# A change to a kernel

A Trainium2 kernel in raw Bass. Each change is traced through the code before it is run; then its result is given, and at the end why.

## The inputs

From the reference program:

~~~python
kernel_name = 'mk_decoder_preln_d1_seqx_r4_8a4c88'
~~~

The reference program's inputs, by name, type and shape:

~~~text
x: float32 [4, 1024, 256]
ctx_1024: float32 [4, 154, 256]
L0_attn_W_in: float32 [256, 1024]
L0_attn_conv_w: float32 [512, 4]
L0_attn_conv_b: float32 [512]
L0_attn_W_x: float32 [512, 32]
L0_attn_W_dt: float32 [512, 512]
L0_attn_b_dt: float32 [512]
L0_attn_A_log: float32 [512, 16]
L0_attn_D: float32 [512]
L0_attn_W_out: float32 [512, 256]
L0_xattn_hW: float32 [256, 256]
L0_xattn_hb: float32 [256]
L0_xattn_cW: float32 [256, 256]
L0_xattn_cb: float32 [256]
L0_xattn_qW: float32 [256, 256]
L0_xattn_qb: float32 [256]
L0_xattn_kW: float32 [256, 256]
L0_xattn_kb: float32 [256]
L0_xattn_vW: float32 [256, 256]
L0_xattn_vb: float32 [256]
L0_xattn_oW: float32 [256, 256]
L0_xattn_ob: float32 [256]
L0_ffn_norm_weight: float32 [256]
L0_ffn_gate_weight: bfloat16 [8, 256]
L0_ffn_gate_bias: bfloat16 [8]
L0_ffn_mlp1_weight: bfloat16 [8, 512, 256]
L0_ffn_mlp1_bias: bfloat16 [8, 512]
L0_ffn_mlp2_weight: bfloat16 [8, 256, 256]
L0_ffn_mlp2_bias: bfloat16 [8, 256]
~~~

## The kernel

This version passes the check below. Parts that the changes do not touch are left out, as marked.

~~~python
from contextlib import ExitStack
import concourse.bass as bass
from concourse import mybir
F32 = mybir.dt.float32
BF16 = mybir.dt.bfloat16
U32 = mybir.dt.uint32
ACT = mybir.ActivationFunctionType
ALU = mybir.AluOpType
AX_X = mybir.AxisListType.X
P = 128
HALF = 512
EPS = 1e-5
LIMIT = 7.0
ALPHA = 1.702
STEP_CAP = 30.0
def decoder_layer(nc, t, out):
    B, S, D = t["x"].shape
    DI = t["W_dt"].shape[0]
    N = t["A_log"].shape[1]
    KTAPS = t["conv_w"].shape[1]
    PAD = KTAPS - 1
    E = t["gate_wT"].shape[1]
    I = t["mlp2_wT"].shape[1]
    LK = t["ctxT"].shape[1] // B
    DK, CT, TT = D // P, DI // P, S // P
    NH = S // HALF
    TH = TT // NH
    KEYS = LK // 2
    ALLK = B * LK
    assert NH == 2 and DK == 2 and I == 2 * P and LK % 2 == 0 and KEYS <= P and E * NH == N
    bd = nc.dram_tensor("b_rows", (B * N, S), F32, kind="Internal").ap()
    combd = nc.dram_tensor("combine_rows", (B * E, S), F32, kind="Internal").ap()
# ... lines 33 to 38 stand in the diff
    with ExitStack() as ctx:
        def sb(name, shape, dt=F32):
            return ctx.enter_context(nc.sbuf_tensor(name, shape, dt))
        def sem(name):
            return ctx.enter_context(nc.semaphore(name))
        w_in = sb("w_in", [P, DK, 2 * DI])
        w_dt = sb("w_dt", [P, CT, DI])
        w_out = sb("w_out", [P, CT, D])
# ... lines 47 to 51 left out
        w2 = sb("w2", [P, E * 2 * D])
        bias1 = sb("bias1", [P, E * 4])
# ... lines 54 to 61 left out
        ident = sb("ident", [P, P])
# ... lines 63 to 66 left out
        shift = sb("shift", [P, 3])
        xt = sb("xt", [P, TT, D])
# ... lines 69 to 72 left out
        dtu = sb("dtu", [P, CT, S])
        b_bc = sb("b_bc", [P, NH, HALF])
        c_tok = sb("c_tok", [P, TT, N])
        stage = sb("stage", [P, TT, DI])
# ... lines 77 to 79 left out
        work = sb("work", [P, 10240])
        wbc = sb("wbc", [P, 2, HALF])
# ... lines 82 to 85 left out
        ssq = sb("ssq", [P, TT])
        mx = sb("mx", [P, TT])
# ... lines 88 to 99 stand in the diff
        TANH_AT = 8192
        NORM_AT = TANH_AT - 8 * TT
        stats = work[:, NORM_AT:NORM_AT + 6 * TT].rearrange("p (a n) -> p a n", n=6)
        mv = work[:, NORM_AT + 6 * TT:TANH_AT].rearrange("p (a n) -> p a n", n=2)
# ... lines 104 to 148 left out
        ps = ctx.enter_context(nc.psum_tensor("ps", [P, 8, HALF], F32))
# ... lines 150 to 156 left out
        act_scaled = sem("act_scaled")
# ... lines 158 to 160 left out
        fold_stored = sem("fold_stored")
        kv_loaded = sem("kv_loaded")
# ... lines 163 to 168 stand in the diff
        comb_stored = sem("comb_stored")
        b_loaded = [sem("b_loaded0"), sem("b_loaded1")]
        wbc_loaded = [sem("wbc_loaded0"), sem("wbc_loaded1")]
# ... lines 172 to 187 left out
        dtu_ready = [sem("dtu_ready_first"), sem("dtu_ready_last")]
        exp_ready = sem("exp_ready")
        dbu_ready = sem("dbu_ready")
        scan_done = sem("scan_done")
        hT_ready = sem("hT_ready")
        hT_used = sem("hT_used")
        p1_ready = sem("p1_ready")
        g_ready = sem("g_ready")
        l_ready = sem("l_ready")
        t_ready = sem("t_ready")
        neg_ready = sem("neg_ready")
        lin_ready = sem("lin_ready")
        u_ready = sem("u_ready")
        a_ready = sem("a_ready")
        aw_ready = sem("aw_ready")
        p2_ready = sem("p2_ready")
# ... lines 204 to 210 left out
        x16_ready = sem("x16_ready")
# ... lines 212 to 217 left out
        halves = range(NH)
        def x_jobs(tiles):
            return [("X", d, c) for d in tiles for c in halves]
        steps = [("S", d, c) for c in halves for d in range(CT)]
        BATCH = CT * NH - 3
# ... lines 223 to 257 left out
            def wait_taken(self, eng, job):
                by_dve = job in self.taken[1]
                eng.wait_ge(dve_freed if by_dve else act_freed,
                            self.before[1 + by_dve] + self.taken[by_dve].index(job) + 1)
# ... lines 262 to 279 left out
        def wait_apart(eng, sem, value):
            eng.wait_ge(sem, value)
            eng.sem_inc(passed, 1)
# ... lines 283 to 289 left out
        KCH = ALLK // 2
        assert KCH <= HALF
# ... lines 292 to 313 stand in the diff
            phases(phase_between(0))
            loop(0, None)
            with eng.Fori(1, B) as b:
# ... lines 317 to 321 left out
        def _(sp):
            def load_x(b, dst, loaded):
                for c in halves:
                    sp.dma_start(dst[:, c * TH:(c + 1) * TH, :],
                                 x_rows[bass.ds(b * S + c * HALF, HALF), :].rearrange("(a p) d -> p a d", p=P)
                                 ).then_inc(loaded[c], 16)
# ... lines 328 to 339 left out
            sp.dma_start(w1[:, :].rearrange("p (e k f) -> p e k f", e=E, k=DK),
                         t["mlp1_wT"].rearrange("e (k p) f -> p e k f", p=P)).then_inc(w_late, 16)
            sp.dma_start(bias1_raw[:, :], t["mlp1_bT"]).then_inc(w_late, 16)
            sp.dma_start(bias2_raw[32:32 + E, :], t["mlp2_b"]).then_inc(w_late, 16)
# ... lines 344 to 350 stand in the diff
                         vo_all.rearrange("p (b f) -> p b f", b=B)).then_inc(fold_stored, 16)
            sp.dma_start(k_rowd.rearrange("b (o f) -> o b f", o=1), k_row.rearrange("o (b f) -> o b f", b=B)
                         ).then_inc(fold_stored, 16)
# ... lines 354 to 359 stand in the diff
                    load_x(b, xn_a, x_in)
                if r is not None:
                    ph.wait_taken(sp, ("V", TT - 1, 0))
                    sp.dma_start(x2d[bass.ds(r * S, S), :].rearrange("(a p) d -> p a d", p=P),
                                 xt[:, :, :]).then_inc(x2_stored, 16)
                if b is not None:
# ... lines 366 to 369 left out
                    sp.dma_start(rows[0:1, 0:LK], k_rowd[bass.ds(b, 1), :]).then_inc(kv_loaded, 16)
                    ph.wait_taken(sp, ("B", 0, NH - 1))
# ... lines 372 to 380 stand in the diff
                if b is not None:
                    wait_apart(sp, b_stored, b * 16 + 16)
            def loop(b, bp):
# ... lines 384 to 394 left out
                def loads(hf, first, last):
# ... lines 396 to 409 stand in the diff
                                             ).then_inc(wbc_loaded[par], 16)
                loads(0, 0, ITS)
# ... lines 412 to 420 left out
            sp.sem_inc(out_stored, STORE_CREDIT)
            over_rows(sp, phases, loop)
            sp.wait_ge(out_stored, B * 2 * 16 + STORE_CREDIT)
# ... lines 424 to 430 stand in the diff
            pool.memset(ones, 1.0).then_inc(consts, 1)
            pool.memset(minus_half[:, :], -0.5).then_inc(consts, 1)
            pool.iota(iota[:, 0, :], [[1, E]], base=0, channel_multiplier=0,
# ... lines 434 to 438 left out
            pool.tensor_copy(ident16[:, :], ident[:, :]).then_inc(consts, 1)
            def norm_scale(n, row, c):
                tiles = slice(c * TH, (c + 1) * TH)
                pool.wait_ge(ve_ready[n], row * NH + c + 1)
                pool.tensor_tensor(rstd[:, tiles], ve[:, tiles], minus_half[:, tiles], ALU.pow
                                   ).then_inc(rstd_ready[n], 1)
            def phases(ph):
                r, b = ph.c_row, ph.a_row
                if r is not None:
                    for c in halves:
                        for d in range(CT // 2):
                            ph.wait_taken(pool, ("Y", d, c))
                            cols = slice(c * HALF, (c + 1) * HALF)
                            pool.tensor_tensor(xc[:, d, cols], xc[:, d, cols], dt[:, d, cols],
                                               ALU.mult).then_inc(gated[0], 1)
# ... lines 454 to 460 left out
                if b is not None:
                    ph.wait_mm(pool, ("T2" if r is not None else "T", DK - 1, NH - 1))
                    pool.sem_inc(passed, 1)
                    pool.memset(stage[:, :, :], 0.0).then_inc(y_zeroed, 1)
# ... lines 465 to 468 left out
                if b is not None:
                    for job in steps[0:BATCH]:
                        _, d, c = job
                        ph.wait_taken(pool, job)
                        cols = slice(c * HALF, (c + 1) * HALF)
# ... lines 474 to 507 stand in the diff
            act.sem_inc(g_ready, 1)
            act.sem_inc(l_ready, 1)
# ... lines 510 to 519 left out
            def scale_weights():
                act.wait_ge(w_early, 4 * 16)
                act.activation(a_neg[:, :], a_log, ACT.Exp).then_inc(act_scaled, 1)
                act.wait_ge(act_scaled, 1)
                act.activation(a_neg[:, :], a_neg[:, :], ACT.Copy, scale=-1.0).then_inc(act_scaled, 1)
                act.activation(w_out[:, :, :], w_out[:, :, :], ACT.Copy, scale=0.5).then_inc(act_scaled, 1)
# ... lines 526 to 551 left out
            def phases(ph):
# ... lines 553 to 639 left out
                if r is not None:
                    act.wait_ge(gap_ready, r + 1)
                    act.activation(tw[:, 1, :], tw[:, 0, :], ACT.Exp).then_inc(gap_exp, 1)
# ... lines 643 to 649 left out
                if b is not None:
                    soft_exps(range(5, BATCH))
                    soft_logs(range(BATCH))
                    soft_exps(range(BATCH, CT * NH))
                    soft_logs(range(BATCH, CT * NH))
# ... lines 655 to 715 stand in the diff
            links = {"a": 0, "c": 0}
            LINKS_A, LINKS_C = 4, 21
            def link(ph, kind, ins):
                row, per_row = (ph.a_row, LINKS_A) if kind == "a" else (ph.c_row, LINKS_C)
                n = links[kind] % per_row + 1
                links[kind] += 1
                ins.then_inc(chain[kind], 1)
# ... lines 723 to 729 stand in the diff
                tiles = range(c * TH, (c + 1) * TH)
# ... lines 731 to 740 left out
            def norm_apply(ph, n, src, dst, done, c):
                dve.wait_ge(rstd_ready[n], (ph.a_row if n == 0 else ph.c_row) * NH + c + 1)
                for a in range(c * TH, (c + 1) * TH):
                    dve.tensor_scalar(dst[:, a, :], src[:, a, :], mv[:, a, 0:1], rstd[:, a:a + 1],
                                      ALU.subtract, ALU.mult).then_inc(done, 1)
            def phases(ph):
                r, b = ph.c_row, ph.a_row
                def convolve(d):
                    ph.wait_mm(dve, ("X", d, NH - 1))
# ... lines 750 to 767 left out
                def step(i):
                    _, d, c = steps[i]
                    dve.wait_ge(soft_ready, b * CT * NH + i + 1)
                    dve.scalar_tensor_tensor(dt[:, d, c * HALF:(c + 1) * HALF], ph.bank(steps[i]),
                                             chan[:, 1, d:d + 1], soft[:, i, :],
                                             ALU.add, ALU.max).then_inc(dve_freed, 1)
# ... lines 774 to 898 left out
            def route(ph):
# ... lines 900 to 908 left out
                dve.tensor_tensor(tw[:, 0, :], m8[:, :, 1], m8[:, :, 0], ALU.subtract).then_inc(gap_ready, 1)
# ... lines 910 to 921 left out
                for n in range(2):
                    ins = dve.tensor_tensor(eq[:, n, :, :], eq[:, n, :, :],
                                            tw[:, 2 + n, :].rearrange("p (a o) -> p a o", o=1).broadcast_to([P, TT, E]),
                                            ALU.mult)
# ... lines 926 to 944 stand in the diff
                        dve.tensor_copy(mix[:, last_half], ps[:, 7, :]).then_inc(mix_taken, 1)
                    elif part == 2:
                        dve.wait_ge(mix_taken, bp * 2 + hf + 2)
                        dve.tensor_tensor(mix[:, :], mix[:, :], flat16, ALU.add).then_inc(mix_added, 1)
                    elif part == 3:
                        dve.wait_ge(mix_added, bp * 2 + hf + 1)
                        dve.tensor_tensor(flat[:, first_half], mix[:, first_half], flat[:, first_half], ALU.add)
# ... lines 952 to 1003 stand in the diff
            over_rows(dve, phases, loop)
# ... lines 1005 to 1011 stand in the diff
                for i, (what, k, c) in enumerate(fold_jobs):
                    bank = ps[:, (FOLD_BANK + i) % 8, :]
# ... lines 1014 to 1033 left out
                    for n, (left, right) in enumerate(pairs):
                        dst = bank[0:left.shape[1], 0:right.shape[1]]
                        mm = pe.matmul(dst, left, right, start=(n == 0), stop=(n == len(pairs) - 1))
                    mm.then_inc(fold_ready, 1)
            def product(bank, pairs):
                for n, (left, right) in enumerate(pairs):
                    mm = pe.matmul(bank, left, right, start=(n == 0), stop=(n == len(pairs) - 1))
                return mm
            def transposes(ph, job, src, idn):
                _, k, c = job
                ph.wait_bank(pe, job)
                for a in range(TH):
                    mm = pe.transpose(ph.bank(job)[:, a * P:(a + 1) * P], src[:, c * TH + a, k * P:(k + 1) * P],
                                      idn[:, :])
                mm.then_inc(mm_ready, 1)
            def phases(ph):
# ... lines 1050 to 1058 left out
                else:
                    ph.wait_taken(pe, ("B", 0, NH - 1) if r is None else ("CT", 0, NH - 1))
                    ph.wait_taken(pe, steps[5])
# ... lines 1062 to 1069 stand in the diff
                if job == ("Y", 2, 0):
                    pe.wait_ge(mix_taken, r * 2 + 1)
                transposes(ph, job, stage, ident)
            def job_o(ph, r, b, job):
                a = job[1]
# ... lines 1075 to 1080 stand in the diff
                                               for d in range(CT)]).then_inc(mm_ready, 1)
            def job_t(ph, r, b, job):
                pe.wait_ge(xn_a_ready, b * TT + (job[2] + 1) * TH)
                transposes(ph, job, xn_a, ident)
            def job_x(ph, r, b, job):
                _, d, c = job
# ... lines 1087 to 1104 left out
            def job_pt(ph, r, b, job):
                _, k, c = job
                pe.wait_ge(probs_ready, r * TT + (c + 1) * TH)
                ph.wait_bank(pe, job)
                for a in range(TH):
                    mm = pe.transpose(ph.bank(job)[0:KEYS, a * P:(a + 1) * P],
# ... lines 1111 to 1134 left out
            def job_c(ph, r, b, job):
# ... lines 1136 to 1138 left out
                for a in range(TT):
                    mm = pe.transpose(ph.bank(job)[:, a * 2 * N:(a + 1) * 2 * N], bc_sb[:, a * P:(a + 1) * P],
                                      ident[0:2 * N, 0:2 * N])
                mm.then_inc(mm_ready, 1)
            def job_s(ph, r, b, job):
                _, d, c = job
# ... lines 1145 to 1147 left out
            def job_n(ph, r, b, job):
                _, k, c = job
# ... lines 1150 to 1152 left out
                for a in range(TH):
                    mm = pe.transpose(bank[:, a * P:(a + 1) * P], nf[:, c * TH + a, k * P:(k + 1) * P],
                                      ident16[:, :])
                mm.then_inc(mm_ready, 1)
            def job_g(ph, r, b, job):
                pe.wait_ge(w_late, 7 * 16)
                ph.wait_bank(pe, job)
                ph.wait_taken(pe, ("N", DK - 1, NH - 1))
                for a in range(TT):
                    mm = product(ph.bank(job)[:, a * E:(a + 1) * E],
                                 [(nfT[:, k, a * P:(a + 1) * P], gate_w[:, k, :]) for k in range(DK)])
                mm.then_inc(mm_ready, 1)
            def job_ct(ph, r, b, job):
                c = job[2]
                if b is None and c == 0:
                    up_products(r, 0, 0, 0, 0)
                pe.wait_ge(comb_ready, r + 1)
                ph.wait_bank(pe, job)
# ... lines 1171 to 1181 stand in the diff
                    mm.then_inc(p1_ready, 1)
# ... lines 1183 to 1194 stand in the diff
                    for a in range(TH):
# ... lines 1196 to 1235 stand in the diff
    import numpy as np
    from concourse.bass_utils import run_bass_kernel_spmd
    v = {name: np.asarray(a) for name, a in inputs.items()}
    attn, cross, ffn = "L0_attn_", "L0_xattn_", "L0_ffn_"
    E, I2, D = v[ffn + "mlp1_weight"].shape
# ... lines 1241 to 1263 left out
~~~

## The check

Each version is built for the chip and then run in the instruction-level simulator with its race detector on. The run must end, and the outputs must be finite and agree with the reference within bounds. A version can fail by a data race, a semaphore race, a deadlock, NaN or inf, wrong values, a read of memory that it has not written, or a refusal by the build. The simulator fills memory that was never written with NaN and refuses most reads of bytes that still belong to an earlier tile. The race detector takes semaphore waits and drains, with what follows from them, as order. Queue order serves between TensorE's matmuls and transposes, except in the row-tile case below; on another engine it does not order a compute instruction's write after an earlier compute instruction's read, whatever the distance. It also counts as data races, when nothing orders them, two engines on one PSUM bank and 32-partition quadrant, reads included; two matmuls from different row tiles of one tiling mode into one bank and quadrant; and two Pool instructions in which different Q7 cores both read or both write the same 16 partitions, the cores being counted from each operand's start partition. A wait on an engine's compute instruction covers its earlier compute instructions. Most reads of SBUF or PSUM bytes last written under another tensor's name are refused, padding included.

## Change 1, to the kernel above

~~~diff
--- before.py
+++ after.py
@@ -33,6 +33,7 @@
     kqd = nc.dram_tensor("kq_rows", (B * P, DK * LK), F32, kind="Internal").ap()
     vod = nc.dram_tensor("vo_rows", (B * KEYS, 2 * D), F32, kind="Internal").ap()
     k_rowd = nc.dram_tensor("key_bias_rows", (B, LK), F32, kind="Internal").ap()
+    w_outd = nc.dram_tensor("halved_w_out", (P, CT * D), F32, kind="Internal").ap()
     x2d = nc.dram_tensor("x2_rows", (B * S, D), F32, kind="Internal").ap()
     x_rows = t["x"].rearrange("b s d -> (b s) d")
     out_rows = out.rearrange("b s d -> (b s) d")
@@ -88,12 +89,13 @@
         negm = sb("negm", [P, TT])
         rsum = sb("rsum", [P, TT])
         rinv = sb("rinv", [P, TT])
-        h = work[:, 0:4096].rearrange("p (c d t) -> p c d t", c=2, d=CT)
-        dbu = work[:, 4096:6144].rearrange("p (r t) -> p r t", r=4)
-        ex_g = work[:, 6144:7168].rearrange("p (j t) -> p j t", j=2)
-        ex_t = work[:, 7168:8192].rearrange("p (j t) -> p j t", j=2)
-        ex_l = work[:, 8192:9216].rearrange("p (j t) -> p j t", j=2)
-        ex_a = work[:, 9216:10240].rearrange("p (j t) -> p j t", j=2)
+        slots = work[:, 0:6 * S].rearrange("p (n t) -> p n t", n=6)
+        def slot(par, d):
+            return slots[:, par * 2 + d if d < 2 else 2 + d, :]
+        ex_sets = [[work[:, at + i * NH * HALF:at + (i + 1) * NH * HALF].rearrange("p (j t) -> p j t", j=2)
+                    for i in range(4)] for at in (6144, 0)]
+        decays = xt[:, :, :].rearrange("p a d -> p (a d)").rearrange("p (r t) -> p r t", r=2)
+        b_bcs = [b_bc[:, :, :].rearrange("p c t -> p (c t)"), w_out[:, :, :].rearrange("p k n -> p (k n)")]
         xp = dtu[:, :, :].rearrange("p a s -> p (a s)")[:, 0:2 * (PAD + S)].rearrange("p (r s) -> p r s", r=2)
         soft = work[:, 0:CT * NH * HALF].rearrange("p (r t) -> p r t", r=CT * NH)
         bc_sb = work[0:2 * N, 6912:6912 + S]
@@ -163,6 +165,8 @@
         pad_ready = sem("pad_ready")
         x_in = [sem("x_in0"), sem("x_in1")]
         xt_loaded = sem("xt_loaded")
+        w_out_saved = sem("w_out_saved")
+        w_out_loaded = sem("w_out_loaded")
         y_zeroed = sem("y_zeroed")
         x2_stored = sem("x2_stored")
         b_stored = sem("b_stored")
@@ -292,22 +296,18 @@
         FOLD_BANK = 4 + CT * NH
         def fold_at(job):
             return fold_jobs.index(job) + 1
-        units_row = N * NH
-        def unit(b, hf, it, par, c):
-            return b * units_row + hf * (units_row // 2) + it * 4 + par * 2 + c
         def state(b, hf, it, par):
             return b * N + hf * (N // 2) + it * 2 + par
         ITS = N // 4
-        DBU_CREDIT, SCAN_CREDIT, HT_CREDIT, AW_CREDIT, A_CREDIT, P2_CREDIT = 8, 4, 2, 4, 2, 4
-        def windows(eng, body):
+        DBU_CREDIT, SCAN_CREDIT, HT_CREDIT, HT_READY_CREDIT = 8, 4, 4, 16
+        EX_CREDIT = 2
+        def turns(eng, body):
             for hf in range(2):
                 for par in range(2):
-                    for c in range(NH):
-                        body(hf, 0, par, c, par == 0 and c == 0)
+                    body(hf, 0, par, par == 0)
                 with eng.Fori(1, ITS) as it:
                     for par in range(2):
-                        for c in range(NH):
-                            body(hf, it, par, c, False)
+                        body(hf, it, par, False)
         STORE_CREDIT = 16
         block = ctx.enter_context(nc.Block())
         def over_rows(eng, phases, loop):
@@ -344,7 +344,8 @@
             sp.dma_start(gate_w[:, :, :], t["gate_wT"].rearrange("(k p) e -> p k e", p=P)).then_inc(w_late, 16)
             sp.dma_start(gate_b[:, :, :], t["gate_b"].partition_broadcast(P)).then_inc(w_late, 16)
             sp.dma_start(norm_w[:, :], t["norm_w"].partition_broadcast(P)).then_inc(w_late, 16)
-            load_x(0, xt, [xt_loaded, xt_loaded])
+            sp.wait_ge(act_scaled, 3)
+            sp.dma_start(w_outd, w_out[:, :, :].rearrange("p k n -> p (k n)")).then_inc(w_out_saved, 16)
             sp.wait_ge(fold_kept, len(fold_jobs))
             sp.dma_start(kqd.rearrange("(b p) (k f) -> p b k f", p=P, k=DK), kq_all).then_inc(fold_stored, 16)
             sp.dma_start(vod.rearrange("(b p) f -> p b f", p=KEYS),
@@ -354,6 +355,12 @@
             sp.wait_ge(fold_stored, 3 * 16)
             def phases(ph):
                 r, b = ph.c_row, ph.a_row
+                if r is not None:
+                    wait_apart(sp, scan_done, (r + 1) * (N * CT) + SCAN_CREDIT)
+                    sp.dma_start(w_out[:, :, :].rearrange("p k n -> p (k n)"), w_outd).then_inc(w_out_loaded, 16)
+                    load_x(r, xt, [xt_loaded, xt_loaded])
+                else:
+                    sp.wait_ge(w_out_saved, 16)
                 if r is not None and b is not None:
                     ph.wait_mm(sp, ("Y", CT - 1, NH - 1))
                     sp.sem_inc(passed, 1)
@@ -372,9 +379,6 @@
                     sp.dma_start(bd[bass.ds(b * N, N), :], bc_sb[0:N, :]).then_inc(b_stored, 16)
                 if r is not None:
                     wait_apart(sp, x2_stored, r * 16 + 16)
-                    wait_apart(sp, x16_ready, r * TT + TT)
-                    if b is not None:
-                        load_x(b, xt, [xt_loaded, xt_loaded])
                     ph.wait_taken(sp, ("CT", 0, NH - 1))
                     sp.dma_start(combd[bass.ds(r * E, E), :], rows[32:32 + E, :]).then_inc(comb_stored, 16)
                     wait_apart(sp, comb_stored, r * 16 + 16)
@@ -396,14 +400,12 @@
                     with sp.Fori(first, last) as it:
                         for par in range(2):
                             if b is not None:
-                                for c in halves:
-                                    wait_apart(sp, dbu_ready, unit(b, hf, it, par, c) * CT + CT)
-                                    sp.dma_start(b_bc[:, c:c + 1, :],
-                                                 bd[bass.ds(state(b, hf, it, par), 1),
-                                                    c * HALF:(c + 1) * HALF].partition_broadcast(P)
-                                                 ).then_inc(b_loaded[c], 16)
+                                wait_apart(sp, dbu_ready, state(b, hf, it, par) * CT + CT)
+                                sp.dma_start(b_bcs[par].rearrange("p (o t) -> p o t", o=1),
+                                             bd[bass.ds(state(b, hf, it, par), 1), :].partition_broadcast(P)
+                                             ).then_inc(b_loaded[par], 16)
                             if bp is not None:
-                                wait_apart(sp, aw_ready, state(bp, hf, it, par) * 2 + 2)
+                                wait_apart(sp, aw_ready, state(bp, hf, it, par) - 1 + EX_CREDIT)
                                 sp.dma_start(wbc[:, par:par + 1, :],
                                              combd[bass.ds(bp * E + it * 2 + par, 1),
                                                    hf * HALF:(hf + 1) * HALF].partition_broadcast(P)
@@ -424,7 +426,7 @@
         @block.gpsimd
         def _(pool):
             pool.sem_inc(dbu_ready, DBU_CREDIT)
-            pool.sem_inc(aw_ready, AW_CREDIT)
+            pool.sem_inc(aw_ready, EX_CREDIT)
             for i, value in enumerate((-LIMIT, ALPHA / 2 * LIMIT, 2 * LIMIT)):
                 pool.memset(shift[:, i:i + 1], value).then_inc(shift_set, 1)
             pool.memset(ident[:, :], 0.0).then_inc(consts, 1)
@@ -474,34 +476,29 @@
                         pool.tensor_tensor(dtu[:, d, cols], dt[:, d, cols], xc[:, d, cols],
                                            ALU.mult).then_inc(dtu_ready[0], 1)
             def loop(b, bp):
-                def weigh(hf, it, par, c):
-                    s = unit(bp, hf, it, par, c)
-                    if c == 0:
-                        pool.wait_ge(wbc_loaded[1 - par], (bp * 2 * ITS + hf * ITS + it) * 16 + 16 * par)
-                    wait_apart(pool, p2_ready, s - 3 + P2_CREDIT)
-                    pool.wait_ge(a_ready, s - 1 + A_CREDIT)
-                    pool.tensor_tensor(ex_a[:, c, :], ex_l[:, c, :], wbc[:, 1 - par, :],
+                def weigh(hf, it, par):
+                    ex_a = ex_sets[1 - par if b is None else 0][3]
+                    pool.wait_ge(wbc_loaded[1 - par], (bp * 2 * ITS + hf * ITS + it) * 16 + 16 * par)
+                    pool.wait_ge(a_ready, state(bp, hf, it, par) + EX_CREDIT)
+                    pool.tensor_tensor(ex_a, ex_a, wbc[:, 1 - par:2 - par, :].broadcast_to([P, 2, HALF]),
                                        ALU.mult).then_inc(aw_ready, 1)
-                def body(hf, it, par, c, first):
+                def body(hf, it, par, first):
                     if b is not None:
-                        pool.wait_ge(b_loaded[c], state(b, hf, it, par) * 16 + 16)
-                        pool.wait_ge(dtu_ready[0], b * BATCH + BATCH)
-                        if c == 1:
+                        w = state(b, hf, it, par)
+                        pool.wait_ge(b_loaded[par], (b * 2 * ITS + hf * ITS + it) * 16 + 16)
+                        if hf == 0 and first:
+                            pool.wait_ge(dtu_ready[0], b * BATCH + BATCH)
                             pool.wait_ge(dtu_ready[1], (b + 1) * (CT * NH - BATCH))
-                        for d in range(CT):
-                            pool.wait_ge(scan_done, unit(b, hf, it, par, c) * CT + d + 1)
-                            pool.tensor_tensor(dbu[:, d, :], dtu[:, d, c * HALF:(c + 1) * HALF],
-                                               b_bc[:, c, :], ALU.mult).then_inc(dbu_ready, 1)
-                            if d == 0 and bp is not None and started[0] >= 2:
-                                weigh(hf, it, par, c)
-                    elif started[0] >= 2:
-                        weigh(hf, it, par, c)
-                    started[0] += 1
-                started = [0]
-                windows(pool, body)
+                    for d in range(CT):
+                        if d == 2 and bp is not None and not (hf == 0 and first):
+                            weigh(hf, it, par)
+                        if b is not None:
+                            pool.wait_ge(hT_ready, (w + (-1 if d < 2 else 0)) * TT + HT_READY_CREDIT)
+                            pool.tensor_tensor(slot(par, d), dtu[:, d, :], b_bcs[par], ALU.mult
+                                               ).then_inc(dbu_ready, 1)
+                turns(pool, body)
                 if bp is not None:
-                    for c in range(NH):
-                        weigh(1, ITS, 0, c)
+                    weigh(1, ITS, 0)
             over_rows(pool, phases, loop)
         @block.scalar
         def _(act):
@@ -655,61 +652,62 @@
                 if b is None:
                     ph.wait_all_taken(act)
                 else:
-                    ph.wait_taken(act, steps[CT - 1])
+                    ph.wait_taken(act, steps[-1])
+                    if r is not None:
+                        wait_apart(act, x2_stored, b * 16)
+                        wait_apart(act, x16_ready, b * TT)
+                        wait_apart(act, b_stored, b * 16 + 16)
             def loop(b, bp):
                 if bp is not None:
                     act.wait_ge(shift_set, 3)
                     act.wait_ge(dve_scaled, 5)
-                def body(hf, it, par, c):
+                back = 1 if b is not None else 2
+                def body(hf, it, par):
                     def decay(d):
-                        wait_apart(act, scan_done, unit(b, hf, it, par, c) * CT + d + 3)
-                        act.activation(ps[:, d % 2, :], dt[:, d, c * HALF:(c + 1) * HALF], ACT.Exp,
+                        wait_apart(act, scan_done, state(b, hf, it, par) * CT + d - 1 + SCAN_CREDIT)
+                        act.activation(decays[:, d % 2, :], dt[:, d, :], ACT.Exp,
                                        scale=a_neg[:, bass.ds(it * 2 + (d * N + hf * (N // 2) + par), 1)]
                                        ).then_inc(exp_ready, 1)
-                    def gate_in():
-                        wait_apart(act, a_ready, s - 1 + A_CREDIT)
-                        wait_apart(act, p1_ready, s * 2 + 1)
-                        act.activation(ex_g[:, c, :], ps[:, 4, :], ACT.Relu, scale=-1.0,
-                                       bias=bias1[:, bass.ds(col, 1)]).then_inc(g_ready, 1)
-                    def linear_in():
-                        wait_apart(act, aw_ready, s - 1 + AW_CREDIT)
-                        wait_apart(act, p1_ready, s * 2 + 2)
-                        act.activation(ex_l[:, c, :], ps[:, 5, :], ACT.Relu, scale=-1.0,
-                                       bias=bias1[:, bass.ds(col + 2, 1)]).then_inc(l_ready, 1)
-                    def gate_tanh_():
-                        wait_apart(act, g_ready, s + 2)
-                        act.activation(ex_t[:, c, :], ex_g[:, c, :], ACT.Tanh, scale=-ALPHA / 2,
-                                       bias=shift[:, 1:2]).then_inc(t_ready, 1)
-                    def negated():
-                        wait_apart(act, t_ready, s + 1)
-                        act.activation(ex_g[:, c, :], ex_g[:, c, :], ACT.Identity, bias=shift[:, 0:1]
-                                       ).then_inc(neg_ready, 1)
-                    def linear():
-                        wait_apart(act, l_ready, s + 2)
-                        act.activation(ex_l[:, c, :], ex_l[:, c, :], ACT.Relu, scale=-1.0,
-                                       bias=shift[:, 2:3]).then_inc(lin_ready, 1)
-                    if bp is not None:
-                        s = unit(bp, hf, it, par, c)
-                        col = it * 8 + (par * 4 + c)
-                    expert = (gate_in, linear_in, gate_tanh_, negated, linear) if bp is not None else ()
+                    def gate_in(j):
+                        if j == 0:
+                            wait_apart(act, u_ready, s + 1 - back + EX_CREDIT)
+                        wait_apart(act, p1_ready, s * 4 + (j * 2 + 1))
+                        act.activation(ex_g[:, j, :], ps[:, 4, :], ACT.Relu, scale=-1.0,
+                                       bias=bias1[:, bass.ds(col + j, 1)]).then_inc(g_ready, 1)
+                    def linear_in(j):
+                        if j == 0:
+                            wait_apart(act, a_ready, s + 1 - back + EX_CREDIT)
+                        wait_apart(act, p1_ready, s * 4 + (j * 2 + 2))
+                        act.activation(ex_l[:, j, :], ps[:, 5, :], ACT.Relu, scale=-1.0,
+                                       bias=bias1[:, bass.ds(col + (2 + j), 1)]).then_inc(l_ready, 1)
                     if b is not None:
                         decay(0)
                         decay(1)
-                    for step in expert[0:1]:
-                        step()
+                    if bp is not None:
+                        ex_g, ex_t, ex_l, _ = ex_sets[par if b is None else 0]
+                        s = state(bp, hf, it, par)
+                        col = it * 8 + par * 4
+                        for j in range(2):
+                            gate_in(j)
+                            linear_in(j)
+                        wait_apart(act, g_ready, s * 2 + 3)
+                        act.activation(ex_t, ex_g, ACT.Tanh, scale=-ALPHA / 2, bias=shift[:, 1:2]
+                                       ).then_inc(t_ready, 1)
+                    if bp is not None and b is not None:
+                        wait_apart(act, t_ready, s + 1)
+                        act.activation(ex_g, ex_g, ACT.Identity, bias=shift[:, 0:1]).then_inc(neg_ready, 1)
                     if b is not None:
                         decay(2)
-                    for step in expert[1:3]:
-                        step()
+                    if bp is not None and b is not None:
+                        wait_apart(act, l_ready, s * 2 + 3)
+                        act.activation(ex_l, ex_l, ACT.Relu, scale=-1.0, bias=shift[:, 2:3]
+                                       ).then_inc(lin_ready, 1)
                     if b is not None:
                         decay(3)
-                        for step in expert[3:5]:
-                            step()
                 with act.Fori(0, 2) as hf:
                     for it in range(ITS):
                         for par in range(2):
-                            for c in halves:
-                                body(hf, it, par, c)
+                            body(hf, it, par)
             over_rows(act, phases, loop)
         @block.vector
         def _(dve):
@@ -723,7 +721,8 @@
                 wait_apart(dve, chain[kind], row * per_row + n)
             dve.sem_inc(scan_done, SCAN_CREDIT)
             dve.sem_inc(hT_used, HT_CREDIT)
-            dve.sem_inc(a_ready, A_CREDIT)
+            dve.sem_inc(a_ready, EX_CREDIT)
+            dve.sem_inc(u_ready, EX_CREDIT)
             dve.sem_inc(mix_taken, 1)
             def norm_stats(ph, n, src, c):
                 kind, row = ("a", ph.a_row) if n == 0 else ("c", ph.c_row)
@@ -926,19 +925,19 @@
                 link(ph, "c", ins)
                 dve.tensor_tensor(comb[:, :, :], eq[:, 0, :, :], eq[:, 1, :, :], ALU.add).then_inc(comb_ready, 1)
             def loop(b, bp):
-                def accumulate(hf, it, par, c, a):
-                    u = unit(b, hf, it, par, c) - 1
-                    ta = (1 - c) * TH + a
-                    n = it * 2 + (hf * (N // 2) + par - (1 if c == 0 else 0))
-                    dve.wait_ge(hT_ready, u * TH + a + 1)
-                    dve.scalar_tensor_tensor(stage[:, ta, :], ps[:, 2 + a % 2, :], c_tok[:, ta, bass.ds(n, 1)],
-                                             stage[:, ta, :], ALU.mult, ALU.add).then_inc(hT_used, 1)
+                back = 1 if b is not None else 2
+                def accumulate(hf, it, par, a):
+                    w = state(b, hf, it, par) - 1
+                    n = it * 2 + (hf * (N // 2) + par - 1)
+                    dve.wait_ge(hT_ready, w * TT + (a + 1 + HT_READY_CREDIT))
+                    dve.scalar_tensor_tensor(stage[:, a, :], ps[:, a % 4, :], c_tok[:, a, bass.ds(n, 1)],
+                                             stage[:, a, :], ALU.mult, ALU.add).then_inc(hT_used, 1)
                 def finalize(hf, part):
                     flat16 = xc16[:, hf * TH:(hf + 1) * TH, :].rearrange("p a d -> p (a d)")
                     flat = res[:, :, :].rearrange("p a d -> p (a d)")
                     first_half, last_half = slice(0, HALF), slice(HALF, 2 * HALF)
                     if part == 0:
-                        dve.wait_ge(p2_ready, unit(bp, hf, ITS - 1, 1, 1) + 1 + P2_CREDIT)
+                        dve.wait_ge(p2_ready, state(bp, hf, ITS - 1, 1) + 1 + EX_CREDIT)
                         dve.wait_ge(res_loaded, (bp * 2 + hf) * 16 + 16)
                         dve.tensor_copy(mix[:, first_half], ps[:, 6, :])
                     elif part == 1:
@@ -952,52 +951,66 @@
                     else:
                         dve.tensor_tensor(flat[:, last_half], mix[:, last_half], flat[:, last_half], ALU.add
                                           ).then_inc(out_ready, 1)
-                def body(hf, it, par, c, first):
+                def body(hf, it, par, first):
                     if b is not None:
-                        u = unit(b, hf, it, par, c)
+                        w = state(b, hf, it, par)
                     if bp is not None:
-                        s = unit(bp, hf, it, par, c)
-                    if hf == 1 and b is None and isinstance(it, int) and (par, c) == (0, 1):
-                        finalize(0, 0)
-                        finalize(0, 1)
-                    for d in range(CT):
-                        if b is not None:
-                            dve.wait_ge(exp_ready, u * CT + d + 1)
-                            dve.wait_ge(dbu_ready, u * CT + d + 1 + DBU_CREDIT)
-                            start = 0.0 if c == 0 else h[:, 0, d, HALF - 1:HALF]
-                            dve.tensor_tensor_scan(h[:, c, d, :], ps[:, d % 2, :], dbu[:, d, :], start,
-                                                   ALU.mult, ALU.add).then_inc(scan_done, 1)
-                        if bp is not None and d == CT - 1:
-                            if b is None:
-                                wait_apart(dve, t_ready, s + 1)
-                                dve.tensor_scalar(ex_g[:, c, :], ex_g[:, c, :], LIMIT, None, ALU.subtract
-                                                  ).then_inc(neg_ready, 1)
-                                dve.wait_ge(l_ready, s + 2)
-                                dve.tensor_scalar(ex_l[:, c, :], ex_l[:, c, :], 2 * LIMIT, -1.0, ALU.min, ALU.mult
-                                                  ).then_inc(lin_ready, 1)
-                            wait_apart(dve, neg_ready, s + 1)
-                            dve.scalar_tensor_tensor(ex_t[:, c, :], ex_t[:, c, :], 1.0, ex_g[:, c, :],
-                                                     ALU.add, ALU.mult).then_inc(u_ready, 1)
-                        if b is not None and not (hf == 0 and first):
-                            accumulate(hf, it, par, c, d)
-                            if d and bp is not None and hf == 1 and isinstance(it, int) and (par, c) == (0, 1):
-                                finalize(0, d + 1)
+                        s = state(bp, hf, it, par)
+                        ex_g, ex_t, ex_l, ex_a = ex_sets[par if b is None else 0]
+                    second = hf == 1 and isinstance(it, int) and par == 1
+                    running = b is not None and not (hf == 0 and first)
+                    def scan(d):
+                        dve.wait_ge(exp_ready, w * CT + d + 1)
+                        dve.wait_ge(dbu_ready, w * CT + d + 1 + DBU_CREDIT)
+                        dve.tensor_tensor_scan(slot(par, d), decays[:, d % 2, :], slot(par, d), 0.0,
+                                               ALU.mult, ALU.add).then_inc(scan_done, 1)
+                    if b is not None:
+                        scan(0)
+                    if running:
+                        for a in range(4):
+                            accumulate(hf, it, par, a)
+                            if bp is not None and second and a < 3:
+                                finalize(0, 2 + a)
+                    if b is not None:
+                        scan(1)
                     if bp is not None:
+                        if b is None:
+                            if second:
+                                finalize(0, 0)
+                                finalize(0, 1)
+                            wait_apart(dve, t_ready, s + 1)
+                            dve.tensor_scalar(ex_g, ex_g, LIMIT, None, ALU.subtract).then_inc(neg_ready, 1)
+                            dve.wait_ge(l_ready, s * 2 + 3)
+                            dve.tensor_scalar(ex_l, ex_l, 2 * LIMIT, -1.0, ALU.min, ALU.mult).then_inc(lin_ready, 1)
+                        wait_apart(dve, neg_ready, s + 1)
+                        dve.scalar_tensor_tensor(ex_t, ex_t, 1.0, ex_g, ALU.add, ALU.mult).then_inc(u_ready, 1)
+                    if running:
+                        accumulate(hf, it, par, 4)
+                    if b is not None:
+                        scan(2)
+                    if running:
+                        accumulate(hf, it, par, 5)
+                        accumulate(hf, it, par, 6)
+                    if b is not None:
+                        scan(3)
+                    if running:
+                        accumulate(hf, it, par, 7)
+                    if bp is not None:
+                        wait_apart(dve, p2_ready, s + 1 - back + EX_CREDIT)
                         wait_apart(dve, lin_ready, s + 1)
-                        dve.wait_ge(u_ready, s + 1)
-                        dve.scalar_tensor_tensor(ex_l[:, c, :], ex_l[:, c, :],
-                                                 1.0 - LIMIT if b is not None else 1.0 + LIMIT, ex_t[:, c, :],
+                        dve.wait_ge(u_ready, s + 1 + EX_CREDIT)
+                        dve.scalar_tensor_tensor(ex_a, ex_l, 1.0 - LIMIT if b is not None else 1.0 + LIMIT, ex_t,
                                                  ALU.add, ALU.mult).then_inc(a_ready, 1)
                         if hf == 1 and b is not None and first:
                             finalize(0, 0)
                             finalize(0, 1)
-                        elif hf == 1 and b is None and isinstance(it, int) and (par, c) == (0, 1):
+                        elif b is None and second:
                             for part in range(2, 5):
                                 finalize(0, part)
-                windows(dve, body)
-                if b is not None:
-                    for a in range(TH):
-                        accumulate(1, ITS, 0, 0, a)
+                turns(dve, body)
+                if b is not None:
+                    for a in range(TT):
+                        accumulate(1, ITS, 0, a)
                 if bp is not None:
                     for part in range(5):
                         finalize(1, part)
@@ -1005,7 +1018,8 @@
             assert links == {"a": LINKS_A * 2, "c": LINKS_C * 2}
         @block.tensor
         def _(pe):
-            pe.sem_inc(p2_ready, P2_CREDIT)
+            pe.sem_inc(p2_ready, EX_CREDIT)
+            pe.sem_inc(hT_ready, HT_READY_CREDIT)
             def fold(ph):
                 pe.wait_ge(w_fold, (FOLD_LOADS + 1) * 16)
                 pe.wait_ge(consts, 6)
@@ -1062,8 +1076,8 @@
             def job_z(ph, r, b, job):
                 _, d, c = job
                 ph.wait_bank(pe, job)
-                if (d, c) == (2, 0):
-                    pe.wait_ge(hT_used, unit(r, 1, ITS - 1, 1, 1) * TH + TH + HT_CREDIT)
+                if c == 0:
+                    pe.wait_ge(hT_used, r * (N * TT) + (N * TT - CT + d + 1 + HT_CREDIT))
                 product(ph.bank(job), [(w_in[:, k, DI + d * P:DI + (d + 1) * P], xnT[:, k, c * HALF:(c + 1) * HALF])
                                        for k in range(DK)]).then_inc(mm_ready, 1)
             def job_y(ph, r, b, job):
@@ -1075,6 +1089,7 @@
                 ph.wait_bank(pe, job)
                 if a == 0:
                     pe.wait_ge(act_scaled, 3)
+                pe.wait_ge(w_out_loaded, r * 16 + 16)
                 for count in gated:
                     pe.wait_ge(count, r * CT + (a // TH + 1) * (CT // 2))
                 product(ph.bank(job)[:, 0:D], [(xc[:, d, a * P:(a + 1) * P], w_out[:, d, :])
@@ -1171,11 +1186,11 @@
                 for a in range(TH):
                     mm = pe.transpose(ph.bank(job)[0:E, a * P:(a + 1) * P], comb[:, c * TH + a, :], ident[:, :])
                 mm.then_inc(mm_ready, 1)
-            def up_products(bp, hf, it, par, c):
-                s = unit(bp, hf, it, par, c)
-                wcol = (it * 2 + par) * (DK * 2 * I) + c * P
+            def up_products(bp, hf, it, par, j):
+                n = state(bp, hf, it, par) * 2 + j
+                wcol = (it * 2 + par) * (DK * 2 * I) + j * P
                 for g, taken in ((0, g_ready), (1, l_ready)):
-                    pe.wait_ge(taken, s + 1)
+                    pe.wait_ge(taken, n + 1)
                     for k in range(DK):
                         mm = pe.matmul(ps[:, 4 + g, :], w1[:, bass.ds(wcol + (k * 2 * I + g * I), P)],
                                        nfT[:, k, hf * HALF:(hf + 1) * HALF], start=(k == 0), stop=(k == DK - 1))
@@ -1183,12 +1198,13 @@
             def loop(b, bp):
                 if bp is not None:
                     pe.wait_ge(dve_scaled, 5)
-                def transpose_states(u, c, tiles):
+                def transpose_states(w, par, tiles):
+                    pe.wait_ge(scan_done, w * CT + CT + SCAN_CREDIT)
                     for a in tiles:
-                        pe.wait_ge(hT_used, u * TH + a + 1)
+                        pe.wait_ge(hT_used, w * TT + (a + 1))
                         for d in range(CT):
-                            mm = pe.transpose(ps[:, 2 + a % 2, d * P:(d + 1) * P],
-                                              h[:, c, d, a * P:(a + 1) * P], ident[:, :])
+                            mm = pe.transpose(ps[:, a % 4, d * P:(d + 1) * P],
+                                              slot(par, d)[:, a * P:(a + 1) * P], ident[:, :])
                         mm.then_inc(hT_ready, 1)
                 def bias_product(hf):
                     pe.wait_ge(mix_taken, bp * 2 + hf + 1)
@@ -1196,40 +1212,43 @@
                         tok = slice((hf * TH + a) * P, (hf * TH + a + 1) * P)
                         pe.matmul(ps[:, 6 + a // 2, (a % 2) * D:(a % 2 + 1) * D], rows[32:32 + E, tok],
                                   bias2[32:32 + E, :], start=(a % 2 == 0), stop=True, skip_group_check=True)
-                def down_product(s, c, col):
-                    pe.wait_ge(aw_ready, s + 1 + AW_CREDIT)
-                    for a in range(TH):
-                        mm = pe.matmul(ps[:, 6 + a // 2, (a % 2) * D:(a % 2 + 1) * D],
-                                       ex_a[:, c, a * P:(a + 1) * P], w2[:, bass.ds(col, D)],
-                                       start=False, stop=True, skip_group_check=True)
+                def down_products(s, par, col):
+                    pe.wait_ge(aw_ready, s + 1 + EX_CREDIT)
+                    ex_a = ex_sets[par if b is None else 0][3]
+                    for j in range(2):
+                        for a in range(TH):
+                            mm = pe.matmul(ps[:, 6 + a // 2, (a % 2) * D:(a % 2 + 1) * D],
+                                           ex_a[:, j, a * P:(a + 1) * P], w2[:, bass.ds(col + j * D, D)],
+                                           start=False, stop=True, skip_group_check=True)
                     mm.then_inc(p2_ready, 1)
-                def body(hf, it, par, c, first):
+                lag = 1 if b is not None else 2
+                def body(hf, it, par, first):
+                    running = b is not None and not (hf == 0 and first)
+                    early = b is None and hf == 0 and first
+                    if bp is not None and not early:
+                        up_products(bp, hf, it, par, 0)
+                    if running:
+                        transpose_states(state(b, hf, it, par) - 1, 1 - par, range(4))
                     if bp is not None:
-                        s = unit(bp, hf, it, par, c)
-                        if not (b is None and hf == 0 and first):
-                            up_products(bp, hf, it, par, c)
+                        up_products(bp, hf, it, par, 1)
+                    if running:
+                        transpose_states(state(b, hf, it, par) - 1, 1 - par, range(4, TT))
                     if bp is not None:
-                        lag = 1 if b is not None else 2
-                        place = par * NH + c - lag
-                        if isinstance(it, int) and place == 0:
+                        s = state(bp, hf, it, par)
+                        if b is not None and isinstance(it, int) and par == lag:
                             bias_product(hf)
-                    if b is not None and not (hf == 0 and first):
-                        transpose_states(unit(b, hf, it, par, c) - 1, 1 - c, range(2, TH))
-                    if bp is not None:
-                        if not isinstance(it, int) or place >= 0:
-                            down_product(s - lag, (c - lag) % NH, it * (4 * D) + place * D)
+                        if not isinstance(it, int) or par >= lag:
+                            down_products(s - lag, (par - lag) % 2, it * (4 * D) + (par - lag) * 2 * D)
                         elif hf == 1:
-                            down_product(s - lag, (c - lag) % NH, (2 * E + place) * D)
-                    if b is not None:
-                        u = unit(b, hf, it, par, c)
-                        pe.wait_ge(scan_done, u * CT + CT + SCAN_CREDIT)
-                        transpose_states(u, c, range(2))
-                windows(pe, body)
-                if b is not None:
-                    transpose_states(unit(b, 1, ITS - 1, 1, 1), 1, range(2, TH))
+                            down_products(s - lag, (par - lag) % 2, (E + par - lag) * 2 * D)
+                        if b is None and isinstance(it, int) and par == 1:
+                            bias_product(hf)
+                turns(pe, body)
+                if b is not None:
+                    transpose_states(state(b, 1, ITS - 1, 1), 1, range(TT))
                 if bp is not None:
-                    for c in range(1 if b is not None else 0, NH):
-                        down_product(unit(bp, 1, ITS - 1, 1, c), c, (2 * E - NH + c) * D)
+                    for back in range(lag, 0, -1):
+                        down_products(state(bp, 1, ITS - 1, 1) + 1 - back, (2 - back) % 2, (E - back) * 2 * D)
             over_rows(pe, phases, loop)
 def kernel(**inputs):
     import concourse.bacc as bacc
~~~

### Trace

1. Hunks in order.
- DRAM `w_outd` is added.
- `h`, `dbu` and the old `ex_*` views give way to six 1024-wide `slots`, two `ex_sets`, `decays` over `xt`, and `b_bcs` over `b_bc` and `w_out`.
- Semaphores `w_out_saved` and `w_out_loaded` are added.
- `unit` and `windows` become `state` and `turns`, with new credits.
- SP saves `w_out`, and at each c-row reloads `w_out` and `xt`. B rows are loaded whole.
- Pool changes `weigh` and the dbu products. ACT changes its waits and body. DVE changes scan, accumulate, finalize and expert order.
- PE changes Z and O waits, `up_products`, `transpose_states` on banks 0-3, and `down_products`.

2. Sizes. `assert NH == 2` gives S=1024, TT=8, TH=4. `DK == 2` gives D=256. The old `h` shape with 4096 elements gives CT=4. `slots` takes 0:6144. Set 0 takes 6144:10240 at the same addresses as the old `ex_g`, `ex_t`, `ex_l` and `ex_a`. Set 1 takes 0:4096. `xt` is 8*256=2048, which gives two decays of 1024. `w_out` is 4*256=1024, one B row. No SBUF is added, and the rearranges divide evenly.

3. Who owns `w_out`? ACT halves it (`act_scaled` 3). SP waits for 3 and saves it, and the first `phases` waits `w_out_saved` 16 before any B row lands there. At row r SP waits `scan_done` (r+1)*N*CT+4. Every scan waited for its dbu product, so Pool has finished reading the B row. PE waits `w_out_loaded` r*16+16 before O. The next B row needs O to have finished reading: SP has passed `ph.wait_taken(sp, ("V", TT - 1, 0))`, a job behind O, and matmuls complete in order. Closed. The place where ACT calls `scale_weights` is left out. Its printed waits are only `w_early` and `act_scaled` itself.

4. `xt` as decays. Before loop b with r present, ACT waits `x2_stored` b*16, `x16_ready` b*TT and the last step taken. The first two are what SP waited for before its old load, now with b=r+1. The reload waits for all scans. Each row still gets one load, so `xt_loaded` counts are unchanged. For b=0 nothing has been loaded into `xt`.

5. Decay reuse. decay(d) waits for a real `scan_done` of 4w+d-1. At w=0, d=0 that is -1, and it passes. At w=5, d=0 it is 19, scan(2) of state 4, the last reader of half 0. decay(3) at w=5 needs 22, scan(1) of state 5. These match the `d % 2` use. `dt[:, d, :]` needs both halves, which `steps[-1]` gives.

6. B rows. SP for state w waits real dbu 4w-4, meaning states up to w-2, the last user of `b_bcs[par]`. `b_loaded[par]` rises once per it: for hf=0, it=1 Pool waits 32 on either parity. Correct. Each buffer has its own semaphore, as the Trainium skill's DMA page asks for in-flight slots.

7. Slots. For d<2, slot par*2+d was last used by state w-2. The Pool wait leaves real `hT_ready` (w-1)*8, which is w-2 transposed. For d=2,3 the slot is shared with w-1, and the wait is 8w. At w=0 the threshold is 8 or 16 against credit 16. Is there a cycle? dbu(2) of w needs transposes 4..7 of w-1. Those need accumulates 0..3, which DVE issues after scan(0) and before scan(2). PE's intervening `up_products(...,1)` needs ACT's gate_in(0) and linear_in(0), which need u and a of the previous state and `up_products(...,0)`, ahead of it on PE; decay(0) and decay(1) before them on ACT need no scan of w. No cycle.

8. First slot writes overlap `soft` at 0:4096. Pool waits for both `dtu_ready` counts in the first turn, and the second comes from DVE after its steps. That covers DVE reads and, through `soft_ready`, ACT writes. The area 4096:6144 was already Pool's, with weaker waits.

9. Transposes and accumulates. PE waits real `hT_used` 8w+a-3, so accumulate a-4 has freed bank a%4. At w=0, a=4 it needs 1. DVE waits `hT_ready` 8w+a+1+16, the exact transpose. Does anything order the DVE read-modify-write of `stage[:, a, :]`? Accumulate (w,a) waits on a PE transpose that waited for accumulates up to (w,a-4), and that includes (w-1,a). Closed. `n` is N-1 in the tail.

10. Banks 0-3 on entry. The first transpose waits for all scans of state 0, which follow DVE's steps and ACT's exps. On exit Z(d,0) waits real 124+d+1 accumulates of the row, the last read of bank d. Z(3,0) needs all 128, which also covers `stage` for Y if Y follows it. The job list is left out. The mix wait at Y(2,0) fits bank 6, with Z(0..3,0) in banks 0-3 ahead of it.

11. Expert counts. up(j) waits `g_ready` 2s+j+1 with credit 1, the previous gate read. `p1_ready` 4s+2j+1 and +2 match. Tanh waits 2s+3, both gates plus credit. Gate writing waits u(s-1), and linear waits a(s-1). Does Tanh overwrite `ex_t` while a(s-1) reads it? linear_in(0) has already waited for `a_ready`, ahead of Tanh. Closed. With b None, `back` 2 matches two sets by parity.

12. `ex_a`. a(s) waits down(s-1) (or s-2 with b None). weigh waits real `a_ready` equal to its turn's state, the previous a. down waits aw s+1+2. Could DVE block on down(s-1)? PE issues it in turn s after transposes that DVE's accumulates 0..3 free, and Pool weighs s-1 at d==2 of turn s, before dbu(2). Those accumulates precede a(s) on DVE, so it is reached. SP's wbc wait leaves weigh(s-2) done, the old user of that half.

13. Does the last loop reuse set 0 too soon, with `back`=2 right after `back`=1? The wait alone covers only s-2, but ACT waited all jobs taken in the phases between, and DVE's part follows its whole previous loop. Set 1 lies over finished slots. Data that persists in the loop cannot lie in `work`, because the old mixed loop overwrote all of it.

14. Mix banks at hf=1. Mixed loop: turn par 0 does down(E-1), DVE finalizes 0 and 1 at its end, and bias waits `mix_taken` at par 1. Drain loop: par 1 does down(E-1), DVE runs finalize 0,0 and 0,1 before `t_ready`, then PE adds bias. weigh(E-1) ran in Pool's par 0 turn. Neither order is circular. At hf=0 bias meets banks 6 and 7: PE has seen a `g_ready` that follows ACT's `steps[-1]` wait. Weight columns (2e+j)*D and the tails (E-back)*2D agree.

15. `bc_sb` under `ex_g` and `ex_t`: ACT now waits `b_stored` b*16+16, and PE's C reads precede `p1_ready`. Operands: the scans run in SBUF, Pool touches only SBUF, and each matmul output is at most 512 fp32.

16. Forecast: no fault was found. The riskiest new access is the B row landing in `w_out`, closed by `pe.wait_ge(w_out_loaded, r * 16 + 16)` together with SP's wait for job V. The remaining doubt lies in the left-out job order and the placement of `scale_weights`.

Verdict before the run: it passes the check (chance of passing: 82 in 100).

### Result

The version passed the check.

## Why change 1 passed

A near version failed with a data race:

~~~text
RaceCondition: Single-core race (core 0)
WRITE(work) without proper synchronization with prior op READ(work) that updates b_stored to 32, but this WRITE only waited on b_stored >= 16. The prior op is SDMA packets on HWDGE queue of SP (qSPDynamicHW) engines 0,1,2,3,4,5,6,7,8,9,10,11,12,13,14,15 (#51 on engine 0).
Prior Instruction I-264 :  SP DMACopy out=[dt.float32@b_rows_set:R[SP_tmp_262][[1024, 16], [1, 1024]], R64[SP_bcreg1_lo:SP_bcreg1_hi]] in=[dt.float32@work_set+6912:[[10240, 16], [1, 1024]], R64[SP_bcreg1_lo:SP_bcreg1_hi]] queue=qSPDynamicHW mode=Copy oob_is_err=True cce_op=AluOpType.bypass single_packet=False ant_dge_precooked=True  update:S[b_stored]+=16
[cut]
~~~

From that version to this one:

~~~diff
--- before.py
+++ after.py
@@ -657,4 +657,5 @@
                         wait_apart(act, x2_stored, b * 16)
                         wait_apart(act, x16_ready, b * TT)
+                        wait_apart(act, b_stored, b * 16 + 16)
             def loop(b, bp):
                 if bp is not None:
~~~

`bc_sb` is `work[0:2 * N, 6912:6912 + S]`, and SP stores it to `bd` by DMA. Set 0 puts `ex_g` at 6144:8192 less `ex_t`, so `ex_g[:, 1, :]` is 6656:7168 and `ex_t` is 7168:8192; both overlap it.

Before change 1, ACT reached `ex_g[:, 1, :]` only after decays that waited for scans of unit 0. Tanh on the first half of `ex_t` followed `decay(2)`, which needed one real scan. A scan needs `dbu_ready`, Pool's product needs `b_loaded`, and SP issues that load after `wait_apart(sp, b_stored, b * 16 + 16)`.

Now `gate_in(1)` and Tanh come before `decay(2)`, and at state 0 `decay(0)` and `decay(1)` need no real scan of the new row. That chain is gone. The added ACT wait `wait_apart(act, b_stored, b * 16 + 16)` replaces it; for b = 1 it asks for 32.

The near version differs only by that line. Its message names the store reading `work_set+6912`, which raises `b_stored` to 32, and a write that had waited only for 16. The writing instruction is cut from the message; likely it is an ACT write to `ex_g[:, 1, :]`. The deciding rule, that the full completion count frees the source, agrees with the message and the Trainium skill's DMA page.

On a chip. No chip run of this version is shown, and a pass in the simulator leaves that open.

The trace in hindsight. Step 15 decided it: it placed `bc_sb` under `ex_g` and `ex_t` and closed the overlap with "ACT now waits `b_stored` b*16+16". It did not show why the older scan chain no longer served, and step 16 ranked the B row in `w_out` as riskier. Steps 3, 8, 10 and 13 lean on left-out lines: the job order, the placement of `scale_weights`, which DVE instruction raises `dtu_ready[1]`, and `wait_all_taken`. The pass settles the doubts about job order and `scale_weights` for the simulator's check only.

To carry over. When a change moves writes ahead of a wait that indirectly covered a DMA's read of the same bytes, recompute that wait at the first trip less its credit, and look for a direct wait on the DMA's full completion count.
